# Logic-network scoring of gathered embeddings with NOT, AND and OR layers

A Trainium2 kernel in raw Bass, and a series of changes to it. Each change is traced through the code, then its result is given.

The kernel gathers embedding rows, turns them on `pe`, and splits the operands of its `products` calls into an fp16 high and low part, so that each of those products is three matmuls accumulated in PSUM. Three hardware loops over four blocks of 512 rows run in turn: a NOT phase that stores rows to `t_rows`, an AND phase that stores partial sums to `and_dram`, and an OR phase that adds the top layers and writes `out`. `pe` does turns and products, `act` the activations and high parts, `dve` the low parts, scales and running sums, `pool` the gathers and cross-partition maxima, and `sp` most loads and stores. The engines run independently, and only counted semaphores order them: `mm_full`, `act_freed` and `dve_freed` for the four `mm` banks, `turned` and `taken` for `tp`, `tl_full` and `tl_freed` for `tl`, and completion semaphores for the DMAs.

## The inputs

The reference program's inputs, by name, type and shape:

~~~text
dense_ctx: float32 [2048, 16]
ids: int32 [2048, 8]
tbl_0: float32 [1250, 1024]
tbl_1: float32 [1000, 1024]
tbl_2: float32 [1250, 1024]
tbl_3: float32 [12500, 1024]
tbl_4: float32 [1000, 1024]
tbl_5: float32 [1250, 1024]
tbl_6: float32 [12500, 1024]
tbl_7: float32 [1250, 1024]
W_top1: float32 [1040, 512]
b_top1: float32 [512]
W_top2: float32 [512, 256]
b_top2: float32 [256]
W_top3: float32 [256, 1]
L0_rec_Wn1: float32 [1024, 1024]
L0_rec_bn1: float32 [1024]
L0_rec_Wn2: float32 [1024, 1024]
L0_rec_bn2: float32 [1024]
L0_rec_Wa1: float32 [2048, 1024]
L0_rec_ba1: float32 [1024]
L0_rec_Wa2: float32 [1024, 1024]
L0_rec_ba2: float32 [1024]
L0_rec_Wo1: float32 [2048, 1024]
L0_rec_bo1: float32 [1024]
L0_rec_Wo2: float32 [1024, 1024]
L0_rec_bo2: float32 [1024]
L0_rec_not_idx: int32 [2]
L0_rec_and_pairs: int32 [2, 2]
L0_rec_or_pairs: int32 [1, 2]
~~~

## The kernel

This version passes the check below. Parts that the changes do not touch are left out, as marked.

~~~python
from contextlib import ExitStack
import numpy as np
import concourse.bass as bass
from concourse import mybir
B, F, H = 2048, 8, 1024
D, M1, M2 = 16, 512, 256
TABLE_ROWS = [1250, 1000, 1250, 12500, 1000, 1250, 12500, 1250]
TABLE_START = [sum(TABLE_ROWS[:f]) for f in range(F)]
ALL_ROWS = sum(TABLE_ROWS)
NOTS, AND_PAIRS, OR_PAIRS = 2, 2, 1
P = 128
KT = H // P
MT1, MT2 = M1 // P, M2 // P
BLOCK = 512
BLOCKS = B // BLOCK
RT = BLOCK // P
TILES = B // P
HALF = H // 2
SLOTS = 2 * (AND_PAIRS + OR_PAIRS)
C_NOT = 0
C_PX = C_NOT + NOTS
C_PT = C_PX + SLOTS
C_ALL = C_PT + SLOTS
COLS = C_ALL + F
SKIP = 1 << 20
K_FIELD, K_START, K_LAST, K_ROW, K_IDENT = 0, F, 2 * F, 3 * F, 3 * F + TILES
K_COLS = K_IDENT + P
# ... lines 28 to 31 left out
S_COLS = S_W3 + MT2
RING = 4
G_FOLD = 2 * KT
G_NOT = NOTS * 2 * KT
G_AND = AND_PAIRS * KT + MT1
G_OR = KT + 2 * MT1
# ... lines 38 to 40 left out
R_NOT, R_AND, R_OR = NOTS * RT, 2 * AND_PAIRS * RT, 3 * RT
R0_NOT = RT
R0_AND = R0_NOT + BLOCKS * R_NOT + 2 * RT
R0_OR = R0_AND + BLOCKS * R_AND
T_OR = MT1 + MT2 + 1
T_STORES = 16 * (1 + BLOCKS * NOTS * RT // 2)
R_STORES = 16 * (1 + BLOCKS * RT // 2)
SEEN = F * RT
SEEN_FIRST = 6
SPLIT_NOT = 1 + BLOCKS * NOTS * KT
SPLIT_AND = SPLIT_NOT + BLOCKS * AND_PAIRS * KT
PAIR_SLICES, SLICE = 2 * KT, 2 * H
IN_N2, IN_FA, IN_FO, IN_WT = KT, 2 * KT, 2 * KT + KT // 2, 3 * KT
X_BN1, X_BA1, X_BO1, X_N1, X_N2, X_FA, X_FO, X_WT, X_ROW, X_JOB, X_ALL = 0, 1, 2, 3, 4, 5, 6, 7, 8, 10, 12
U_N1, U_N2, U_FA, U_FO, U_WT, U_X, U_H, U_ALL, U_RA, U_RO, U_REM, U_JOB = 0, 1, 2, 3, 4, 5, 7, 9, 10, 11, 12, 13
V_NOT1, V_NOT2, V_TOPA, V_TOPO, V_TOPR, V_BOUND = 0, 2, 4, 5, 6, 7
EXPONENT = 0x7F800000
LEAST = 2.0 ** -46
NOT_STEPS = NOTS * 34
def build(nc, table, ids, fields, consts, smalls, bn2, wn1, wn2, pair_w, w2ta, w2to, wt1, wt1d,
          wt2, dense_t, out):
    fp32, fp16, i32 = mybir.dt.float32, mybir.dt.float16, mybir.dt.int32
    ALU, ACT, AX = mybir.AluOpType, mybir.ActivationFunctionType, mybir.AxisListType
    MAX = bass.bass_isa.ReduceOp.max
    ctx = ExitStack()
    with ctx:
        def sb(name, shape, dt=fp32):
            return ctx.enter_context(nc.sbuf_tensor(name, shape, dt))
        def sem(name):
            return ctx.enter_context(nc.semaphore(name))
        def dram(name, shape, dt=fp32):
            return nc.dram_tensor(name, shape, dt, kind="Internal").ap()
# ... lines 73 to 79 left out
        W = sb("W", [P, 16 * 2 * H], fp16)
        X = sb("X", [P, 4, 2, KT, BLOCK], fp16)
# ... lines 82 to 116 left out
        def as_rows(slot):
            return X[:, slot, :, :, :].rearrange("p h k n -> p (h k n)").bitcast(fp32)
# ... lines 119 to 136 left out
        mm = ctx.enter_context(nc.psum_tensor("mm", [P, RING, BLOCK], fp32))
        tp = ctx.enter_context(nc.psum_tensor("tp", [P, 2, BLOCK], fp32))
        tl = ctx.enter_context(nc.psum_tensor("tl", [P, 2, BLOCK], fp32))
# ... lines 140 to 184 left out
        def _(sp):
# ... lines 186 to 191 left out
            for n in range(G_FOLD):
                if n >= RING:
                    sp.wait_ge(mm_full, n - RING + 1)
                w = w2ta if n < KT else w2to
                sp.dma_start(fold_w[:, n % RING, :, :].rearrange("p k m -> p (k m)"), w[n % KT]).then_inc(fold_in[n % RING], 16)
                if n == 1:
                    sp.dma_start(W[:, 0:KT * 2 * H].bitcast(fp32), wn1).then_inc(wn1_in, 16)
                if n == RING:
                    sp.dma_start(W[:, KT * 2 * H:2 * KT * 2 * H].bitcast(fp32), wn2).then_inc(wn2_in, 16)
                    sp.dma_start(bnb, bn2.partition_broadcast(P)).then_inc(bn2_in, 16)
                    for q, s in enumerate(t_stored + [and_out, y_out, job_stored] + rem_stored):
                        sp.dma_start(token[q:q + 1, :], consts[0:1, 0:P]).then_inc(s, 16)
            sp.wait_ge(lo_done, IN_FO + KT // 2)
            sp.dma_start(fo_split, X[:, 3, :, :, :].rearrange("p h k n -> p (h k n)")).then_inc(fo_out, 16)
            sp.wait_ge(fo_out, 16)
            sp.wait_ge(lo_done, IN_WT + KT // 2)
            sp.dma_start(wt_split, Wt[:, :]).then_inc(wt_out, 16)
            def job_load(i, c):
                sp.wait_ge(job_lo, i * 4 + (c + 1))
                sp.dma_start(job_in_f, pair_w[bass.ds(i * 4 + c, 1), :, :].rearrange("a p n -> (a p) n")).then_inc(job_read, 16)
            def job_store(i, c):
                sp.wait_ge(job_lo, i * 4 + (c + 2))
                sp.dma_start(pair_split[bass.ds(i * 4 + c, 1), :, :].rearrange("a p n -> (a p) n"),
                             job_out.rearrange("p h n -> p (h n)")).then_inc(job_stored, 16)
            def rem_store(i, t):
                sp.wait_ge(seen_done, i * SEEN + (1 + (t + 1) * F))
                sp.dma_start(rem_rows[bass.ds(i * BLOCK + t * P, P), :], rem_acc[:, t % 2, :]).then_inc(rem_stored[t % 2], 16)
            with sp.Fori(0, BLOCKS) as i:
                for j in range(NOTS):
                    job_load(i, 2 * j)
                    job_store(i, 2 * j)
                    job_load(i, 2 * j + 1)
                    for bt in range(RT):
                        if bt == 1:
                            rem_store(i, 2 * j)
                        if bt == 2:
                            job_store(i, 2 * j + 1)
                        g = G0_NOT + j * 2 * KT + KT + 2 * bt + 1
                        sp.wait_ge(act_freed, i * G_NOT + (g + 1))
                        sp.dma_start(t_rows[bass.ds(i * BLOCK + (j * B + bt * P), P), :],
                                     t_out[:, bt % 2, :]).then_inc(t_stored[bt % 2], 16)
                    rem_store(i, 2 * j + 1)
            sp.wait_ge(job_stored, 16 * (1 + PAIR_SLICES))
            def pair_slice(m, q):
                sp.dma_start(W_pair[:, m, :, :].rearrange("p h n -> p (h n)"), pair_split[q]).then_inc(slice_in[m], 16)
            for m in range(KT):
                if m < KT // 2:
                    g = G0_NOT + (BLOCKS - 1) * G_NOT + 2 * KT + 2 * m + 1
                else:
                    g = G0_AND - 1
                    if m == KT // 2:
                        for n in range(2 * RT):
                            sp.wait_ge(first_in[n], 32)
                sp.wait_ge(mm_full, g + 1)
                pair_slice(m, m)
            sp.wait_ge(wt_out, 16)
            for s in range(2):
                sp.wait_ge(t_stored[s], T_STORES)
                sp.wait_ge(rem_stored[s], R_STORES)
            sp.dma_start(Wt[:, :], wt_split).then_inc(wt_back, 16)
            for m in range(KT):
                sp.wait_ge(mm_full, G0_AND + (BLOCKS - 1) * G_AND + KT + m + 1)
                pair_slice(m, KT + m)
            sp.wait_ge(mm_full, G0_OR - MT1)
            def rem_load(i, t):
                sp.wait_ge(turned[1], i * R_OR + (R0_OR - 2 * RT if t == 0 else R0_OR + t))
                sp.dma_start(rem_sum, rem_rows[bass.ds(i * BLOCK + t * P, P), :]).then_inc(rem_in, 16)
                sp.wait_ge(rem_summed, i * RT + (t + 1))
                for j in range(NOTS):
                    sp.dma_start(rem_t[j], t_rows[bass.ds(i * BLOCK + (j * B + t * P), P), :]).then_inc(rem_t_in[j], 16)
            with sp.Fori(0, BLOCKS) as i:
                rem_load(i, 0)
                sp.wait_ge(and_out, 16 * (1 + BLOCKS))
                sp.wait_ge(tl_full, i * T_OR + 1)
                sp.wait_ge(y_out, i * 16 + 16)
                sp.sem_inc(sp_holds, 1)
                sp.dma_start(dens, dense_t[:, bass.ds(i * BLOCK, BLOCK)]).then_inc(dense_in, 16)
                sp.dma_start(acc[:, :, :].rearrange("p m n -> p (m n)"), and_dram[bass.ds(i * P, P), :]).then_inc(and_in, 16)
                for t in range(1, RT):
                    rem_load(i, t)
                sp.wait_ge(y_ready, i + 2)
                sp.dma_start(out.rearrange("b o -> o b")[:, bass.ds(i * BLOCK, BLOCK)], acc[0:1, 0, :]).then_inc(y_out, 16)
            sp.wait_ge(y_out, 16 * (1 + BLOCKS))
        @block.gpsimd
        def _(pool):
            def hold(what, value):
                pool.wait_ge(what, value)
                pool.sem_inc(pool_holds, 1)
            def gather(dst, source, bound, index):
                return pool.indirect_dma_start(dst, None, source, bass.IndirectOffsetOnAxis(ap=index, axis=0),
                                               bounds_check=bound, oob_is_err=False)
            def pair_row(tile, slot, buf, n, i=None, per=0):
                gather(rows[:, buf, :], table, ALL_ROWS - 1,
                       stage[:, tile // RT, tile % RT, C_PX + slot:C_PX + slot + 1]).then_inc(x_in[buf], 16)
                hold(x_in[buf], 16 * (n + 1) if i is None else i * per + 16 * (n + 1))
                gather(rows[:, buf, :], t_rows, NOTS * B - 1,
                       stage[:, tile // RT, tile % RT, C_PT + slot:C_PT + slot + 1]).then_inc(row_in[buf], 16)
            def over_partitions(c, n, asked, i=None, per=0):
                hold(max_asked, asked if i is None else i * per + asked)
                pool.partition_all_reduce(all_max[:, c:c + n], part_max[:, c:c + n], channels=P,
                                          reduce_op=MAX).then_inc(max_known, 1)
            hold(idx_ready, 1)
            for t in range(RT):
                gather(not_rows[:, t, :], table, ALL_ROWS - 1, idx[:, t, C_NOT:C_NOT + 1]).then_inc(not_in[t], 16)
            over_partitions(X_BN1, 4, 1)
            over_partitions(X_N2, 1, 2)
# ... lines 298 to 300 left out
            with pool.Fori(0, BLOCKS) as i:
                for t in range(RT):
                    hold(not_in[t], i * (16 * NOTS) + 16)
                hold(seen_done, i * SEEN + 1)
                pool.tensor_copy(stage[:, 0, :, :], idx[:, bass.ds(i * RT, RT), :]).then_inc(staged, 1)
                pool.tensor_copy(stage[:, 1, :, :], idx[:, bass.ds(i * RT + RT, RT), :]).then_inc(staged, 1)
                hold(staged, i * 2 + 2)
                for j in range(NOTS):
                    asked = 5 + 3 * j
                    for t in range(RT):
                        hold(turned[1], i * R_NOT + (j * RT + t + 1))
                        gather(not_rows[:, t, :], table, ALL_ROWS - 1,
                               stage[:, j, t, C_NOT + 1 - j:C_NOT + 2 - j]).then_inc(not_in[t], 16)
                    if j == 0:
                        hold(lo_done, IN_WT + KT // 2)
# ... lines 316 to 321 left out
                        if n < 2:
                            hold(seen_done, i * SEEN + 1)
                        else:
                            hold(seen_done, i * SEEN + n)
                        gather(seen[n % 2], table, ALL_ROWS - 1,
                               stage[:, 0, t, C_ALL + f:C_ALL + f + 1]).then_inc(seen_in[n % 2], 16)
            hold(job_stored, 16 * (1 + PAIR_SLICES))
            for n in list(range(RT, 2 * RT)) + list(range(RT)):
                if n < RT:
                    hold(turned[1], R0_AND - 3 * RT + n + 1)
                gather(first_rows[n], table, ALL_ROWS - 1,
                       idx[:, n % RT, C_PX + n // RT:C_PX + n // RT + 1]).then_inc(first_in[n], 16)
            over_partitions(X_ALL, 1, 5 + 3 * NOTS * BLOCKS + 1)
            for s in range(2):
                hold(t_stored[s], T_STORES)
            for n in range(2 * RT):
                hold(first_in[n], 16)
                gather(first_rows[n], t_rows, NOTS * B - 1,
                       idx[:, n % RT, C_PT + n // RT:C_PT + n // RT + 1]).then_inc(first_in[n], 16)
            with pool.Fori(0, BLOCKS) as i:
                hold(turned[1], i * R_AND + R0_AND)
                pool.tensor_copy(stage[:, 0, :, :], idx[:, bass.ds(i * RT, RT), :]).then_inc(staged, 1)
                pool.tensor_copy(stage[:, 1, :, :], idx[:, bass.ds(i * RT + RT, RT), :]).then_inc(staged, 1)
                hold(staged, i * 2 + (2 * BLOCKS + 2))
                for n in range(R_AND):
# ... lines 347 to 351 left out
            with pool.Fori(0, BLOCKS) as i:
                for s in range(2):
                    hold(row_in[s], i * (16 * RT) + 16 * used)
                pool.tensor_copy(stage[:, 0, :, :], idx[:, bass.ds(i * RT, RT), :]).then_inc(staged, 1)
                pool.tensor_copy(stage[:, 1, :, :], idx[:, bass.ds(i * RT + RT, RT), :]).then_inc(staged, 1)
                hold(staged, i * 2 + (4 * BLOCKS + 2))
                for n in range(2 * RT):
# ... lines 359 to 361 left out
        def _(pe):
            pe.wait_ge(consts_in, 16)
            pe.wait_ge(wt_in, 16)
            def turn(src, r, i=None, per=0):
                for h in range(2):
                    if i is not None or r:
                        pe.wait_ge(taken[h], r if i is None else i * per + r)
                    for k in range(KT // 2):
                        kk = h * (KT // 2) + k
                        last = pe.transpose(tp[:, h, k * P:(k + 1) * P], src[:, kk * P:(kk + 1) * P], ident)
                    last.then_inc(turned[h], 1)
            def products(bank, pairs):
                n = 0
                for a, b in pairs:
                    for pa, pb in ((0, 0), (0, 1), (1, 0)):
                        last = pe.matmul(bank, a(pa), b(pb), start=(n == 0), stop=(n == 3 * len(pairs) - 1))
                        n += 1
                return last
# ... lines 380 to 397 left out
            with pe.Fori(0, BLOCKS) as i:
                for j in range(NOTS):
# ... lines 400 to 411 left out
                    for bt in range(RT):
# ... lines 413 to 416 left out
                        for nh in range(2):
                            g = G0_NOT + j * 2 * KT + KT + 2 * bt + nh
                            pe.wait_ge(act_freed, i * G_NOT + (g - RING + 1))
                            products(mm[:, g % RING, :],
                                     [(lambda h, k=k: Hb[:, h, k, bt * P:(bt + 1) * P],
                                       lambda h, k=k: W_not[:, KT + k, h, nh * HALF:(nh + 1) * HALF])
                                      for k in range(KT)]).then_inc(mm_full, 1)
            def pair_group(bank, m, s0):
                return products(mm[:, bank, :],
                                [(lambda h, k=k: W_pair[:, m, h, k * P:(k + 1) * P],
                                  lambda h, k=k: X[:, s0 + k // KT, h, k % KT, :]) for k in range(2 * KT)])
            def top_group(bank, m, weights, x):
                return products(mm[:, bank, :],
                                [(lambda h, k=k: weights[:, k // 2, h, (k % 2) * M1 + m * P:(k % 2) * M1 + (m + 1) * P],
                                  lambda h, k=k: x[:, h, k, :]) for k in range(KT)])
            for n in range(2 * RT):
                pe.wait_ge(first_in[n], 32)
                turn(first_rows[n], R0_AND - 2 * RT + n)
            with pe.Fori(0, BLOCKS) as i:
                for pair in range(AND_PAIRS):
                    for h in range(2):
                        pe.wait_ge(taken[h], i * R_AND + (R0_AND + pair * 2 * RT))
                    for m in range(KT):
                        g = G0_AND + pair * KT + m
                        pe.wait_ge(slice_in[m], 16)
                        pe.wait_ge(act_freed, i * G_AND + (g - RING + 1))
                        pair_group(g % RING, m, 2 * pair).then_inc(mm_full, 1)
                        n = pair * 2 * RT + m
                        pe.wait_ge(row_in[n % 2], i * (16 * R_AND // 2) + 16 * (n // 2 + 1))
                        turn(rows[:, n % 2, :], R0_AND + n, i, R_AND)
                pe.wait_ge(h_split, i * (2 * KT) + (SPLIT_NOT + 2 * KT))
                for m in range(MT1):
                    g = G0_AND + AND_PAIRS * KT + m
                    pe.wait_ge(act_freed, i * G_AND + (g - RING + 1))
                    top_group(g % RING, m, Fs, Hb).then_inc(mm_full, 1)
            used = BLOCKS * R_AND // 2
            pe.wait_ge(act_freed, G0_OR)
            with pe.Fori(0, BLOCKS) as i:
                for h in range(2):
                    pe.wait_ge(taken[h], i * R_OR + R0_OR)
                for m in range(KT):
                    pe.wait_ge(slice_in[m], 32)
                    if m < RING:
                        pe.wait_ge(dve_freed, i * (2 * MT1) + (MT1 + m + 1))
                    else:
                        pe.wait_ge(act_freed, i * KT + (G0_OR + m - RING + 1))
                    pair_group(m % RING, m, 0).then_inc(mm_full, 1)
                    if m % 2:
                        pe.wait_ge(rem_summed, i * RT + (m // 2 + 2))
                        turn(rem_sum, R0_OR + m // 2, i, R_OR)
                pe.wait_ge(h_split, i * KT + (SPLIT_AND + KT))
                for h in range(2):
                    pe.wait_ge(taken[h], i * R_OR + (R0_OR + RT))
                pe.wait_ge(dense_in, i * 16 + 16)
                pe.wait_ge(top_in, 32)
                pe.wait_ge(fo_in, 16)
                pe.wait_ge(wt_back, 16)
                for m in range(MT1):
                    for q, (weights, x) in enumerate(((Fs, Hb), (Ts, X[:, 2, :, :, :]))):
                        n = 2 * m + q
                        if n < RING:
                            pe.wait_ge(act_freed, i * KT + (G0_OR + KT - RING + n + 1))
                        else:
                            pe.wait_ge(dve_freed, i * (2 * MT1) + (2 * MT1 + n - RING + 1))
                        top_group(n % RING, m, weights, x).then_inc(mm_full, 1)
                        if q:
                            pe.wait_ge(tl_freed, i * T_OR + max(m, 1))
                            pe.matmul(tl[:, m % 2, :], wt1ds[:, m * P:(m + 1) * P], dens,
                                      start=True, stop=True).then_inc(tl_full, 1)
                        pe.wait_ge(row_in[n % 2], i * (16 * RT) + 16 * (used + n // 2 + 1))
                        turn(rows[:, n % 2, :], R0_OR + RT + n, i, R_OR)
                pe.wait_ge(h1_ready, i * MT1 + MT1)
                for m in range(MT2):
                    pe.wait_ge(tl_freed, i * T_OR + (MT1 + m))
                    for k in range(MT1):
                        last = pe.matmul(tl[:, m % 2, :], wt2s[:, k, m * P:(m + 1) * P], acc[:, k, :],
                                         start=(k == 0), stop=(k == MT1 - 1))
                    last.then_inc(tl_full, 1)
                pe.wait_ge(tl_freed, i * T_OR + (MT1 + MT2 + 1))
                for k in range(MT2):
                    last = pe.matmul(tl[0:1, 0, :], small[:, S_W3 + k:S_W3 + k + 1], tmp[:, k, :],
                                     start=(k == 0), stop=(k == MT2 - 1))
                last.then_inc(tl_full, 1)
        @block.scalar
        def _(act):
            A = nc.scalar.activation
            def take(r, slot, t, scale, i=None, per=0):
                for h in range(2):
                    act.wait_ge(turned[h], (r if i is None else i * per + r) + 1)
                    A(X[:, slot, 0, h * KT // 2:(h + 1) * KT // 2, t * P:(t + 1) * P],
                      tp[:, h, :].rearrange("p (k b) -> p k b", k=KT // 2),
                      ACT.Copy, scale=up[:, scale:scale + 1]).then_inc(high[h], 1)
            def fold_out(n):
                act.wait_ge(mm_full, n + 1)
                dst = F32[:, n, :] if n < KT else Fo32[:, n - KT, :]
                A(dst, mm[:, n % RING, :], ACT.Copy).then_inc(act_freed, 1)
            def split_in_place(n, hi, whole, scale, ready):
                act.wait_ge(scaled, ready)
                if n >= 2:
                    act.wait_ge(lo_done, n - 1)
                A(copied[n % 2], whole, ACT.Copy).then_inc(copy_done, 1)
                act.wait_ge(copy_done, n + 1)
                A(hi, copied[n % 2], ACT.Copy, scale=up[:, scale:scale + 1]).then_inc(hi_done, 1)
            def slice_of(n):
                if n < IN_FA:
                    return W_not[:, n, 0, :], W_not[:, n, :, :].rearrange("p h n -> p (h n)").bitcast(fp32), \
                        (U_N1 if n < KT else U_N2), (1 if n < KT else 2)
                src, c, base, ready = ((Fs, U_FA, IN_FA, 3) if n < IN_FO else
                                       (Fos, U_FO, IN_FO, 5) if n < IN_WT else (Ts, U_WT, IN_WT, 5))
                v = src[:, n - base, :, :]
                return v[:, 0, :], v.rearrange("p h n -> p (h n)").bitcast(fp32), c, ready
            def split(n):
                hi, whole, scale, ready = slice_of(n)
                split_in_place(n, hi, whole, scale, ready)
            for n in range(RING):
                fold_out(n)
            for n in range(KT):
                split(2 * n)
                split(2 * n + 1)
                fold_out(RING + n)
            for n in range(RING):
                split(IN_FA + n)
                fold_out(RING + KT + n)
            act.wait_ge(slot_scaled, 1)
            for t in range(RT):
                take(t, 0, t, U_X)
            act.wait_ge(tl_full, 1)
            for n in range(IN_FO, IN_WT + KT // 2):
                split(n)
            act.wait_ge(fo_out, 16)
            def job(i, c):
                act.wait_ge(job_scaled, i * 4 + (c + 1))
                act.wait_ge(job_stored, i * 64 + 16 * (c + 1))
                A(job_out[:, 0, :], job_in_f, ACT.Copy,
                  scale=up[:, U_JOB + c % 2:U_JOB + c % 2 + 1]).then_inc(job_hi, 1)
            with act.Fori(0, BLOCKS) as i:
                for j in range(NOTS):
                    for m in range(KT):
                        g = G0_NOT + j * 2 * KT + m
                        act.wait_ge(mm_full, i * G_NOT + (g + 1))
                        act.wait_ge(h_split, i * (NOTS * KT) + max(j * KT + m, 1))
                        for dst in (Hb[:, 0, m, :], tmp[:, m % 2, :]):
                            last = A(dst, mm[:, g % RING, :], ACT.Relu, bias=b_not[:, j, m:m + 1],
                                     scale=u[:, V_NOT1 + j:V_NOT1 + j + 1])
                        last.then_inc(act_freed, 1)
                        if m == 4:
                            job(i, 2 * j)
                    act.wait_ge(slot_scaled, i * NOTS + (j + 2))
                    for bt in range(RT):
                        take(R0_NOT + j * RT + bt, 1 - j, bt, U_X + 1 - j, i, R_NOT)
                        act.wait_ge(t_stored[bt % 2], i * (16 * NOTS * RT // 2) + 16 * (1 + j * RT // 2 + bt // 2))
                        for nh in range(2):
                            g = G0_NOT + j * 2 * KT + KT + 2 * bt + nh
                            act.wait_ge(biased, i * (NOTS * KT) + (j * KT + 2 * bt + nh + 1))
                            A(t_out[:, bt % 2, nh * HALF:(nh + 1) * HALF], mm[:, g % RING, :],
                              ACT.Tanh).then_inc(act_freed, 1)
                        if bt == 1:
                            job(i, 2 * j + 1)
            for s in range(2):
                act.wait_ge(t_stored[s], T_STORES)
            act.wait_ge(scaled, 6)
            for n in range(2 * RT):
                take(R0_AND - 2 * RT + n, n // RT, n % RT, U_ALL)
            act.wait_ge(scaled, 7)
            with act.Fori(0, BLOCKS) as i:
                for pair in range(AND_PAIRS):
                    for m in range(KT):
                        g = G0_AND + pair * KT + m
                        act.wait_ge(mm_full, i * G_AND + (g + 1))
                        act.wait_ge(h_split, i * (2 * KT) + (SPLIT_NOT + pair * KT + m - 1))
                        dsts = ((Hb[:, 0, m, :],) if pair == 0 else ()) + (tmp[:, m % 2, :],)
                        for dst in dsts:
                            last = A(dst, mm[:, g % RING, :], ACT.Relu, bias=b_pair[:, 0, m:m + 1],
                                     scale=u_pair[:, m:m + 1])
                        last.then_inc(act_freed, 1)
                        n = pair * 2 * RT + m
                        take(R0_AND + n, 2 * (1 - pair) + m // RT, m % RT, U_ALL, i, R_AND)
                act.wait_ge(and_out, i * 16 + 16)
                for m in range(MT1):
                    g = G0_AND + AND_PAIRS * KT + m
                    act.wait_ge(mm_full, i * G_AND + (g + 1))
                    A(acc[:, m, :], mm[:, g % RING, :], ACT.Copy,
                      scale=u[:, V_TOPA:V_TOPA + 1]).then_inc(act_freed, 1)
                act.wait_ge(act_freed, i * G_AND + (G0_AND + G_AND))
                act.dma_start(and_dram[bass.ds(i * P, P), :],
                              acc[:, :, :].rearrange("p m n -> p (m n)")).then_inc(and_out, 16)
            act.dma_start(Fw[:, :], fo_split).then_inc(fo_in, 16)
            act.dma_start(wt2s, wt2.rearrange("p (k n) -> p k n", k=MT1)).then_inc(top_in, 16)
            act.dma_start(wt1ds, wt1d).then_inc(top_in, 16)
            with act.Fori(0, BLOCKS) as i:
                for m in range(KT):
                    act.wait_ge(mm_full, i * G_OR + (G0_OR + m + 1))
                    if m == 0:
                        act.wait_ge(y_ready, i + 1)
                    act.wait_ge(h_split, i * KT + (SPLIT_AND + m - 1))
                    for dst in (Hb[:, 0, m, :], tmp[:, m % 2, :]):
                        last = A(dst, mm[:, m % RING, :], ACT.Relu, bias=b_pair[:, 1, m:m + 1],
                                 scale=u_pair[:, KT + m:KT + m + 1])
                    last.then_inc(act_freed, 1)
                    if m % 2:
                        take(R0_OR + m // 2, 2, m // 2, U_REM, i, R_OR)
                for m in range(MT1):
                    for n in (2 * m, 2 * m + 1):
                        take(R0_OR + RT + n, n // RT, n % RT, U_ALL, i, R_OR)
                    act.wait_ge(tl_freed, i * T_OR + (m + 2))
                    A(acc[:, m, :], acc[:, m, :], ACT.Relu, bias=c1[:, m:m + 1]).then_inc(h1_ready, 1)
                for m in range(MT2):
                    act.wait_ge(tl_full, i * T_OR + (1 + MT1 + m + 1))
                    A(tmp[:, m, :], tl[:, m % 2, :], ACT.Relu,
                      bias=small[:, S_T2 + m:S_T2 + m + 1]).then_inc(tl_freed, 1)
                act.wait_ge(tl_full, i * T_OR + (1 + T_OR))
                A(acc[0:1, 0, :], tl[0:1, 0, :], ACT.Copy).then_inc(y_ready, 1)
                act.wait_ge(y_ready, i + 2)
                act.sem_inc(tl_freed, 1)
        @block.vector
        def _(dve):
            V = nc.vector
            steps = [0]
            def step(ins, i=None, per=0):
                steps[0] += 1
                ins.then_inc(dve_step, 1)
                dve.wait_ge(dve_step, steps[0] if i is None else i * per + steps[0])
            dve.sem_inc(dve_freed, 2 * MT1)
            dve.sem_inc(tl_freed, 1)
# ... lines 641 to 648 left out
            def scratch(*shape):
                n = int(np.prod(shape))
                v = scr[:, at[0]:at[0] + n]
                at[0] += n
                if len(shape) == 2:
                    v = v.rearrange("p (a b) -> p a b", a=shape[0])
                return v
            ids_i = scr[:, 0:TILES * F].bitcast(i32).rearrange("p (t f) -> p t f", f=F)
            fields_i = scr[:, TILES * F:TILES * F + F].bitcast(i32)
            Q = NOTS + SLOTS
# ... lines 659 to 668 left out
            def over_tiles(v, n):
                return v.unsqueeze(1).to_broadcast([P, TILES, n])
# ... lines 671 to 699 left out
            def masked(cols, n, rows_ap, mask):
                dst = idxf[:, :, cols:cols + n]
                step(V.tensor_scalar(dst, rows_ap, -float(SKIP), None, ALU.add))
                step(V.tensor_tensor(dst, dst, over_tiles(mask, n), ALU.mult))
                step(V.tensor_scalar(dst, dst, float(SKIP), None, ALU.add))
# ... lines 705 to 730 left out
            def largest(dst, src):
                return V.tensor_reduce(dst, src, AX.X, ALU.max, apply_absolute_value=True)
            def col(t, c):
                return t[:, c:c + 1]
            def scale_from(c, value, i=None, per=0):
                step(V.tensor_scalar(col(down, c), value, LEAST, None, ALU.max), i, per)
                step(V.tensor_scalar(col(down, c).bitcast(i32), col(down, c).bitcast(i32), EXPONENT, None,
                                     ALU.bitwise_and), i, per)
                step(V.tensor_scalar(col(down, c), col(down, c), 2.0 ** -14, None, ALU.mult), i, per)
                step(V.reciprocal(col(up, c), col(down, c)), i, per)
            def sized(c, slices):
                for n, v in enumerate(slices):
                    largest(col(piece, n), v).then_inc(dve_step, 1)
                    steps[0] += 1
                dve.wait_ge(dve_step, steps[0])
                step(V.tensor_reduce(col(part_max, c), piece[:, 0:len(slices)], AX.X, ALU.max))
            def ask():
                asked[0] += 1
                dve.sem_inc(max_asked, 1)
            def f32_slices(v, n):
                return [v[:, s, :, :].rearrange("p h n -> p (h n)").bitcast(fp32) for s in n]
            def split_scale(n):
                return U_N1 if n < IN_N2 else U_N2 if n < IN_FA else U_FA if n < IN_FO else U_FO if n < IN_WT else U_WT
            def lo_in_place(n, v):
                dve.wait_ge(hi_done, n + 1)
                V.scalar_tensor_tensor(out=v[:, 1, :], in0=copied[n % 2], scalar=col(up, split_scale(n)), in1=v[:, 0, :],
                                       op0=ALU.mult, op1=ALU.subtract).then_inc(lo_done, 1)
# ... lines 758 to 772 left out
            def slot_scales(j, i=None, per=0):
                scale_from(U_X + j, col(all_max, X_ROW + j), i, per)
                bound = col(piece, 15)
                step(V.scalar_tensor_tensor(out=bound, in0=col(all_max, X_ROW + j), scalar=col(u, V_BOUND),
                                            in1=col(all_max, X_BN1), op0=ALU.mult, op1=ALU.add), i, per)
                scale_from(U_H + j, bound, i, per)
                step(V.tensor_scalar(b_not[:, j, :], small[:, S_N1:S_N1 + KT], col(up, U_H + j), None, ALU.mult), i, per)
                step(V.scalar_tensor_tensor(out=col(u, V_NOT1 + j), in0=col(up, U_H + j), scalar=col(down, U_X + j),
                                            in1=col(down, U_N1), op0=ALU.mult, op1=ALU.mult), i, per)
                step(V.tensor_tensor(col(u, V_NOT2 + j), col(down, U_H + j), col(down, U_N2), ALU.mult), i, per)
                dve.sem_inc(slot_scaled, 1)
# ... lines 784 to 799 left out
            def take(r, slot, t, scale, i=None, per=0):
                for h in range(2):
                    half = slice(h * KT // 2, (h + 1) * KT // 2)
                    dve.wait_ge(high[h], (r if i is None else i * per + r) + 1)
                    V.scalar_tensor_tensor(out=X[:, slot, 1, half, t * P:(t + 1) * P],
                                           in0=tp[:, h, :].rearrange("p (k b) -> p k b", k=KT // 2),
                                           scalar=col(up, scale),
                                           in1=X[:, slot, 0, half, t * P:(t + 1) * P],
                                           op0=ALU.mult, op1=ALU.subtract).then_inc(taken[h], 1)
# ... lines 809 to 828 left out
            def hidden_lo(m, count, i, per):
                dve.wait_ge(act_freed, i * per + count)
                V.tensor_tensor(Hb[:, 1, m, :], tmp[:, m % 2, :], Hb[:, 0, m, :], ALU.subtract).then_inc(h_split, 1)
            def see(i, n):
                dve.wait_ge(seen_in[n % 2], i * (16 * SEEN // 2) + 16 * (n // 2 + 1))
                largest(col(piece, n % (SEEN // NOTS)) if n % (SEEN // NOTS) < 15 else col(field_run, 1),
                        seen[n % 2])
                t, f = n // F, n % F
                total = rem_acc[:, t % 2, :]
                if f == 0:
                    dve.wait_ge(rem_stored[t % 2], i * (16 * RT // 2) + 16 * (1 + t // 2))
                    V.tensor_scalar(total, seen[n % 2], col(rem_w, f), None, ALU.mult).then_inc(seen_done, 1)
                else:
                    dve.wait_ge(seen_done, i * SEEN + (n + 1))
                    V.scalar_tensor_tensor(out=total, in0=seen[n % 2], scalar=col(rem_w, f), in1=total,
                                           op0=ALU.mult, op1=ALU.add).then_inc(seen_done, 1)
            base = steps[0]
            PER = NOT_STEPS
            with dve.Fori(0, BLOCKS) as i:
                for j in range(NOTS):
                    def ask_for(k):
                        dve.sem_inc(max_asked, 1)
                    def known(k):
                        dve.wait_ge(max_known, i * (3 * NOTS) + (5 + 3 * j + k + 1))
                    def job_max(c):
                        dve.wait_ge(job_read, i * 64 + 16 * (c + 1))
                        step(largest(col(part_max, X_JOB + c % 2), job_in_f), i, PER)
                        ask_for(2 * (c % 2))
                    def job_scale(c):
                        known(2 * (c % 2))
                        scale_from(U_JOB + c % 2, col(all_max, X_JOB + c % 2), i, PER)
                        step(V.tensor_copy(slice_max[:, bass.ds(i * 4 + c, 1)], col(all_max, X_JOB + c % 2)), i, PER)
                        step(V.tensor_copy(slice_down[:, bass.ds(i * 4 + c, 1)], col(down, U_JOB + c % 2)), i, PER)
                        dve.sem_inc(job_scaled, 1)
                    def job_rest(c):
                        dve.wait_ge(job_hi, i * 4 + (c + 1))
                        V.scalar_tensor_tensor(out=job_out[:, 1, :], in0=job_in_f, scalar=col(up, U_JOB + c % 2),
                                               in1=job_out[:, 0, :], op0=ALU.mult, op1=ALU.subtract).then_inc(job_lo, 1)
                    for m in range(KT):
                        hidden_lo(m, G0_NOT + j * 2 * KT + m + 1, i, G_NOT)
                        if m == 2:
                            job_max(2 * j)
                        if m == 3:
                            job_scale(2 * j)
                        if m == 4:
                            job_rest(2 * j)
                        if m in (0, 1, 3, 5):
                            t = (0, 1, 3, 5).index(m)
                            dve.wait_ge(not_in[t], i * (16 * NOTS) + 16 * (j + 2))
                            step(largest(col(rowmax, t), not_rows[:, t, :]), i, PER)
                        if m == 5:
                            step(V.tensor_reduce(col(part_max, X_ROW + 1 - j), rowmax[:, 0:RT], AX.X, ALU.max), i, PER)
                            ask_for(1)
                        if m == 6:
                            known(1)
                            slot_scales(1 - j, i, PER)
                        if m < SEEN_FIRST:
                            see(i, j * (SEEN // NOTS) + m)
                    for bt in range(RT):
                        take(R0_NOT + j * RT + bt, 1 - j, bt, U_X + 1 - j, i, R_NOT)
                        if bt == 2:
                            job_rest(2 * j + 1)
                        for nh in range(2):
                            g = G0_NOT + j * 2 * KT + KT + 2 * bt + nh
                            dve.wait_ge(mm_full, i * G_NOT + (g + 1))
                            V.scalar_tensor_tensor(out=mm[:, g % RING, :], in0=mm[:, g % RING, :],
                                                   scalar=col(u, V_NOT2 + j), in1=bnb[:, nh * HALF:(nh + 1) * HALF],
                                                   op0=ALU.mult, op1=ALU.add).then_inc(biased, 1)
                            see(i, j * (SEEN // NOTS) + SEEN_FIRST + 2 * bt + nh + (bt == 3))
                        if bt == 0:
                            job_max(2 * j + 1)
                        if bt == 1:
                            job_scale(2 * j + 1)
                        if bt >= 2:
                            see(i, j * (SEEN // NOTS) + (12 if bt == 2 else 15))
                    dve.wait_ge(seen_done, i * SEEN + (1 + (j + 1) * (SEEN // NOTS)))
                    step(V.tensor_reduce(col(part_max, X_ALL), piece[:, 0:SEEN // NOTS - 1], AX.X, ALU.max), i, PER)
                    step(V.tensor_tensor(col(part_max, X_ALL), col(part_max, X_ALL), col(field_run, 1), ALU.max), i, PER)
                    step(V.tensor_tensor(col(field_run, 0), col(field_run, 0), col(part_max, X_ALL), ALU.max), i, PER)
            assert steps[0] - base == NOT_STEPS, steps[0] - base
            steps[0] = base + BLOCKS * NOT_STEPS
# ... lines 910 to 932 left out
            with dve.Fori(0, BLOCKS) as i:
                for pair in range(AND_PAIRS):
                    for m in range(KT):
# ... lines 936 to 938 left out
                        else:
                            t, p0 = tmp[:, m % 2, :], 3 * m
                            dve.wait_ge(act_freed, i * G_AND + (g + 1))
                            V.tensor_tensor(t, t, Hb[:, 0, m, :], ALU.add).then_inc(pair_step, 1)
                            dve.wait_ge(pair_step, i * (3 * KT) + (p0 + 1))
# ... lines 944 to 982 left out
def weight_slices(w):
    k, m = w.shape
    return np.ascontiguousarray(w.reshape(k // P, P, m // P, P).transpose(2, 1, 0, 3)).reshape(m // P, P, k)
def by_partition(w):
    k, n = w.shape
    return np.ascontiguousarray(w.reshape(k // P, P, n).transpose(1, 0, 2)).reshape(P, k // P * n)
def kernel(**inputs):
# ... lines 990 to 1021 left out
    args = {k: nc.dram_tensor(f"in_{k}", v.shape, mybir.dt.from_np(v.dtype), kind="ExternalInput").ap()
            for k, v in data.items()}
    y = nc.dram_tensor("y", (B, 1), mybir.dt.float32, kind="ExternalOutput").ap()
# ... lines 1025 to 1028 left out
~~~

## The check

Each version is built for the chip and then run in the instruction-level simulator with its race detector on. The run must end, and the outputs must be finite and agree with the reference within bounds. A version can fail by a data race (a PSUM bank conflict among them), a semaphore race, a deadlock, NaN or inf, wrong values, a read of memory that it has not written, or a refusal by the build. The simulator fills memory that was never written with NaN and refuses most reads of bytes that still belong to an earlier tile.

## Change 1, to the kernel above

~~~diff
--- before.py
+++ after.py
@@ -449,8 +449,14 @@
                     g = G0_AND + AND_PAIRS * KT + m
                     pe.wait_ge(act_freed, i * G_AND + (g - RING + 1))
                     top_group(g % RING, m, Fs, Hb).then_inc(mm_full, 1)
-            used = BLOCKS * R_AND // 2
+            used = RT + BLOCKS * R_AND // 2
+            for n in range(2 * RT):
+                pe.wait_ge(row_in[n % 2], 16 * (used + n // 2 + 1))
+                turn(rows[:, n % 2, :], R0_OR - 2 * RT + n)
             pe.wait_ge(act_freed, G0_OR)
+            pe.wait_ge(fo_in, 16)
+            pe.wait_ge(top_in, 32)
+            pe.wait_ge(wt_back, 16)
             with pe.Fori(0, BLOCKS) as i:
                 for h in range(2):
                     pe.wait_ge(taken[h], i * R_OR + R0_OR)
@@ -468,9 +474,6 @@
                 for h in range(2):
                     pe.wait_ge(taken[h], i * R_OR + (R0_OR + RT))
                 pe.wait_ge(dense_in, i * 16 + 16)
-                pe.wait_ge(top_in, 32)
-                pe.wait_ge(fo_in, 16)
-                pe.wait_ge(wt_back, 16)
                 for m in range(MT1):
                     for q, (weights, x) in enumerate(((Fs, Hb), (Ts, X[:, 2, :, :, :]))):
                         n = 2 * m + q
@@ -479,11 +482,11 @@
                         else:
                             pe.wait_ge(dve_freed, i * (2 * MT1) + (2 * MT1 + n - RING + 1))
                         top_group(n % RING, m, weights, x).then_inc(mm_full, 1)
-                        if q:
-                            pe.wait_ge(tl_freed, i * T_OR + max(m, 1))
-                            pe.matmul(tl[:, m % 2, :], wt1ds[:, m * P:(m + 1) * P], dens,
-                                      start=True, stop=True).then_inc(tl_full, 1)
-                        pe.wait_ge(row_in[n % 2], i * (16 * RT) + 16 * (used + n // 2 + 1))
+                    pe.wait_ge(tl_freed, i * T_OR + max(m, 1))
+                    pe.matmul(tl[:, m % 2, :], wt1ds[:, m * P:(m + 1) * P], dens,
+                              start=True, stop=True).then_inc(tl_full, 1)
+                    for n in (2 * m, 2 * m + 1):
+                        pe.wait_ge(row_in[n % 2], i * (16 * RT) + 16 * (used + RT + n // 2 + 1))
                         turn(rows[:, n % 2, :], R0_OR + RT + n, i, R_OR)
                 pe.wait_ge(h1_ready, i * MT1 + MT1)
                 for m in range(MT2):
@@ -531,12 +534,14 @@
             for n in range(RING):
                 fold_out(n)
             for n in range(KT):
-                split(2 * n)
-                split(2 * n + 1)
+                split(n)
                 fold_out(RING + n)
-            for n in range(RING):
-                split(IN_FA + n)
-                fold_out(RING + KT + n)
+            for n in range(KT):
+                split(KT + n)
+                if n < RING:
+                    fold_out(RING + KT + n)
+            for n in range(IN_FA, IN_FO):
+                split(n)
             act.wait_ge(slot_scaled, 1)
             for t in range(RT):
                 take(t, 0, t, U_X)
@@ -559,8 +564,8 @@
                             last = A(dst, mm[:, g % RING, :], ACT.Relu, bias=b_not[:, j, m:m + 1],
                                      scale=u[:, V_NOT1 + j:V_NOT1 + j + 1])
                         last.then_inc(act_freed, 1)
-                        if m == 4:
-                            job(i, 2 * j)
+                        if m in (2, 5):
+                            job(i, 2 * j + m // 3)
                     act.wait_ge(slot_scaled, i * NOTS + (j + 2))
                     for bt in range(RT):
                         take(R0_NOT + j * RT + bt, 1 - j, bt, U_X + 1 - j, i, R_NOT)
~~~

This change adds a run of `turn` calls on `rows` before the last `pe` loop, hoists three waits, reorders that loop's `tl` matmuls and the `act` splits, and issues two `job` calls inside the `m` loop. Two things are to be checked: whether every added `turn` has its gather on `row_in` and its `take`, and whether `job_scaled` reaches each `job`'s count without later `act` work.

In block 3 the AND loop's last eight `take` calls on `act` carry the numbers 100 to 107. The added turns reuse them: `R0_OR - 2 * RT + n` is 100 to 107, so their `taken` waits are met. Their `row_in` waits, though, ask for `16 * 37` to `16 * 40`, counts that in the starting kernel belong to the gathers of OR block 1, and the diff adds no gather on `pool` and no `take` on `act`. That is a fault, but it lies behind the NOT and AND loops.

In block 0 `act` now calls `job(i, 0)` at `m == 2`, just after `act_freed` reaches `G0_NOT + 3`. The call waits for `job_scaled` at 1. `dve` raises it at the end of `job_scale(2 * j)`, which runs at `m == 3` behind `hidden_lo`, and that `hidden_lo` waits for `act_freed` at `G0_NOT + 4`.

The missing count comes from `act`'s activations of `m == 3`, which stand behind the `job` call. `act` waits for `dve` and `dve` for `act`. `pe`, whose four `mm` banks are freed through `act_freed`, stops as well, long before the added turns.

Verdict: it deadlocks.

Result: the version deadlocked.

~~~text
DeadlockException: Deadlock detected!
simulate(): machine quiescent with 41 timeline(s) still parked — deadlock:
  core 0 I-1735: parked on DeviceAcquire { device: Engine { engine: PE, component: WAIT_STAGE }, role: OTHER, parts: DeviceParts { mask: 65535, mode: 0 } }
  core 0 I-1735: parked on SemWait { wait: SyncWait { sync_type: semaphore, id: 175, ant_name: Some("act_freed"), wait_mode: sem_ge_reg, wait_value: None, wait_reg: Some("PE_tmp_1732") }, receive_overhead_ns: 29 }
  core 0 I-1736: parked on DeviceAcquire { device: Engine { engine: PE, component: WAIT_STAGE }, role: OTHER, parts: DeviceParts { mask: 65535, mode: 0 } }
  core 0 I-1737: parked on DeviceAcquire { device: Engine { engine: PE, component: WAIT_STAGE }, role: OTHER, parts: DeviceParts { mask: 65535, mode: 0 } }
[cut]
~~~

## Change 2, to the kernel above

This one passes the check and is taken as given; a later change starts from it.

~~~diff
--- before.py
+++ after.py
@@ -872,11 +872,10 @@
                             job_scale(2 * j)
                         if m == 4:
                             job_rest(2 * j)
-                        if m in (0, 1, 3, 5):
-                            t = (0, 1, 3, 5).index(m)
-                            dve.wait_ge(not_in[t], i * (16 * NOTS) + 16 * (j + 2))
-                            step(largest(col(rowmax, t), not_rows[:, t, :]), i, PER)
                         if m == 5:
+                            for t in range(RT):
+                                dve.wait_ge(not_in[t], i * (16 * NOTS) + 16 * (j + 2))
+                                step(largest(col(rowmax, t), not_rows[:, t, :]), i, PER)
                             step(V.tensor_reduce(col(part_max, X_ROW + 1 - j), rowmax[:, 0:RT], AX.X, ALU.max), i, PER)
                             ask_for(1)
                         if m == 6:
~~~

## Change 3, on top of change 2

This one passes the check and is taken as given; some later changes start from it.

~~~diff
--- before.py
+++ after.py
@@ -46,7 +46,6 @@
 T_STORES = 16 * (1 + BLOCKS * NOTS * RT // 2)
 R_STORES = 16 * (1 + BLOCKS * RT // 2)
 SEEN = F * RT
-SEEN_FIRST = 6
 SPLIT_NOT = 1 + BLOCKS * NOTS * KT
 SPLIT_AND = SPLIT_NOT + BLOCKS * AND_PAIRS * KT
 PAIR_SLICES, SLICE = 2 * KT, 2 * H
@@ -239,20 +238,25 @@
                     g = G0_NOT + (BLOCKS - 1) * G_NOT + 2 * KT + 2 * m + 1
                 else:
                     g = G0_AND - 1
-                    if m == KT // 2:
-                        for n in range(2 * RT):
-                            sp.wait_ge(first_in[n], 32)
                 sp.wait_ge(mm_full, g + 1)
                 pair_slice(m, m)
+            with sp.Fori(0, BLOCKS) as i:
+                sp.wait_ge(act_freed, i * G_AND + (G0_AND + G_AND))
+                sp.dma_start(and_dram[bass.ds(i * P, P), :],
+                             acc[:, :, :].rearrange("p m n -> p (m n)")).then_inc(and_out, 16)
+            for m in range(KT):
+                sp.wait_ge(mm_full, G0_AND + (BLOCKS - 1) * G_AND + KT + m + 1)
+                pair_slice(m, KT + m)
+            sp.wait_ge(mm_full, G0_OR)
+            sp.dma_start(Fw[:, :], fo_split).then_inc(fo_in, 16)
             sp.wait_ge(wt_out, 16)
             for s in range(2):
                 sp.wait_ge(t_stored[s], T_STORES)
                 sp.wait_ge(rem_stored[s], R_STORES)
             sp.dma_start(Wt[:, :], wt_split).then_inc(wt_back, 16)
-            for m in range(KT):
-                sp.wait_ge(mm_full, G0_AND + (BLOCKS - 1) * G_AND + KT + m + 1)
-                pair_slice(m, KT + m)
-            sp.wait_ge(mm_full, G0_OR - MT1)
+            sp.dma_start(wt2s, wt2.rearrange("p (k n) -> p k n", k=MT1)).then_inc(top_in, 16)
+            sp.dma_start(wt1ds, wt1d).then_inc(top_in, 16)
+            sp.wait_ge(and_out, 16 * (1 + BLOCKS))
             def rem_load(i, t):
                 sp.wait_ge(turned[1], i * R_OR + (R0_OR - 2 * RT if t == 0 else R0_OR + t))
                 sp.dma_start(rem_sum, rem_rows[bass.ds(i * BLOCK + t * P, P), :]).then_inc(rem_in, 16)
@@ -261,7 +265,6 @@
                     sp.dma_start(rem_t[j], t_rows[bass.ds(i * BLOCK + (j * B + t * P), P), :]).then_inc(rem_t_in[j], 16)
             with sp.Fori(0, BLOCKS) as i:
                 rem_load(i, 0)
-                sp.wait_ge(and_out, 16 * (1 + BLOCKS))
                 sp.wait_ge(tl_full, i * T_OR + 1)
                 sp.wait_ge(y_out, i * 16 + 16)
                 sp.sem_inc(sp_holds, 1)
@@ -325,13 +328,14 @@
                             hold(seen_done, i * SEEN + n)
                         gather(seen[n % 2], table, ALL_ROWS - 1,
                                stage[:, 0, t, C_ALL + f:C_ALL + f + 1]).then_inc(seen_in[n % 2], 16)
-            hold(job_stored, 16 * (1 + PAIR_SLICES))
-            for n in list(range(RT, 2 * RT)) + list(range(RT)):
+            for n in range(2 * RT):
                 if n < RT:
                     hold(turned[1], R0_AND - 3 * RT + n + 1)
+                if n == RT:
+                    over_partitions(X_ALL, 1, 5 + 3 * NOTS * BLOCKS + 1)
+                    hold(job_stored, 16 * (1 + PAIR_SLICES))
                 gather(first_rows[n], table, ALL_ROWS - 1,
                        idx[:, n % RT, C_PX + n // RT:C_PX + n // RT + 1]).then_inc(first_in[n], 16)
-            over_partitions(X_ALL, 1, 5 + 3 * NOTS * BLOCKS + 1)
             for s in range(2):
                 hold(t_stored[s], T_STORES)
             for n in range(2 * RT):
@@ -570,7 +574,7 @@
                             act.wait_ge(biased, i * (NOTS * KT) + (j * KT + 2 * bt + nh + 1))
                             A(t_out[:, bt % 2, nh * HALF:(nh + 1) * HALF], mm[:, g % RING, :],
                               ACT.Tanh).then_inc(act_freed, 1)
-                        if bt == 1:
+                        if bt == 0:
                             job(i, 2 * j + 1)
             for s in range(2):
                 act.wait_ge(t_stored[s], T_STORES)
@@ -597,12 +601,6 @@
                     act.wait_ge(mm_full, i * G_AND + (g + 1))
                     A(acc[:, m, :], mm[:, g % RING, :], ACT.Copy,
                       scale=u[:, V_TOPA:V_TOPA + 1]).then_inc(act_freed, 1)
-                act.wait_ge(act_freed, i * G_AND + (G0_AND + G_AND))
-                act.dma_start(and_dram[bass.ds(i * P, P), :],
-                              acc[:, :, :].rearrange("p m n -> p (m n)")).then_inc(and_out, 16)
-            act.dma_start(Fw[:, :], fo_split).then_inc(fo_in, 16)
-            act.dma_start(wt2s, wt2.rearrange("p (k n) -> p k n", k=MT1)).then_inc(top_in, 16)
-            act.dma_start(wt1ds, wt1d).then_inc(top_in, 16)
             with act.Fori(0, BLOCKS) as i:
                 for m in range(KT):
                     act.wait_ge(mm_full, i * G_OR + (G0_OR + m + 1))
@@ -881,11 +879,12 @@
                         if m == 6:
                             known(1)
                             slot_scales(1 - j, i, PER)
-                        if m < SEEN_FIRST:
-                            see(i, j * (SEEN // NOTS) + m)
+                        if m == KT - 1:
+                            job_max(2 * j + 1)
+                        see(i, j * (SEEN // NOTS) + m)
                     for bt in range(RT):
                         take(R0_NOT + j * RT + bt, 1 - j, bt, U_X + 1 - j, i, R_NOT)
-                        if bt == 2:
+                        if bt == 1:
                             job_rest(2 * j + 1)
                         for nh in range(2):
                             g = G0_NOT + j * 2 * KT + KT + 2 * bt + nh
@@ -893,13 +892,9 @@
                             V.scalar_tensor_tensor(out=mm[:, g % RING, :], in0=mm[:, g % RING, :],
                                                    scalar=col(u, V_NOT2 + j), in1=bnb[:, nh * HALF:(nh + 1) * HALF],
                                                    op0=ALU.mult, op1=ALU.add).then_inc(biased, 1)
-                            see(i, j * (SEEN // NOTS) + SEEN_FIRST + 2 * bt + nh + (bt == 3))
+                            see(i, j * (SEEN // NOTS) + KT + 2 * bt + nh)
                         if bt == 0:
-                            job_max(2 * j + 1)
-                        if bt == 1:
                             job_scale(2 * j + 1)
-                        if bt >= 2:
-                            see(i, j * (SEEN // NOTS) + (12 if bt == 2 else 15))
                     dve.wait_ge(seen_done, i * SEEN + (1 + (j + 1) * (SEEN // NOTS)))
                     step(V.tensor_reduce(col(part_max, X_ALL), piece[:, 0:SEEN // NOTS - 1], AX.X, ALU.max), i, PER)
                     step(V.tensor_tensor(col(part_max, X_ALL), col(part_max, X_ALL), col(field_run, 1), ALU.max), i, PER)
~~~

## Change 4, on top of change 3

~~~diff
--- before.py
+++ after.py
@@ -220,10 +220,9 @@
                     job_load(i, 2 * j)
                     job_store(i, 2 * j)
                     job_load(i, 2 * j + 1)
+                    rem_store(i, 2 * j)
                     for bt in range(RT):
                         if bt == 1:
-                            rem_store(i, 2 * j)
-                        if bt == 2:
                             job_store(i, 2 * j + 1)
                         g = G0_NOT + j * 2 * KT + KT + 2 * bt + 1
                         sp.wait_ge(act_freed, i * G_NOT + (g + 1))
@@ -574,7 +573,7 @@
                             act.wait_ge(biased, i * (NOTS * KT) + (j * KT + 2 * bt + nh + 1))
                             A(t_out[:, bt % 2, nh * HALF:(nh + 1) * HALF], mm[:, g % RING, :],
                               ACT.Tanh).then_inc(act_freed, 1)
-                        if bt == 0:
+                        if bt == 1:
                             job(i, 2 * j + 1)
             for s in range(2):
                 act.wait_ge(t_stored[s], T_STORES)
~~~

This change issues `rem_store(i, 2 * j)` and `job_store(i, 2 * j + 1)` earlier on `sp`, and calls `job(i, 2 * j + 1)` on `act` at `bt == 1`. Two things are to be checked: whether `rem_store` gets its `seen_done` count without a later `sp` instruction, and whether the `job_hi` awaited by `job_rest(2 * j + 1)` can come without a `biased` increment that follows that wait.

`rem_store(i, 2 * j)` waits for `seen_done` at `i * SEEN + 16 * j + 9`. `dve` calls `see(i, j * (SEEN // NOTS) + m)` for all eight `m`, and with the starting count of 1 the eighth brings exactly that value. Before it, `job_max(2 * j + 1)` needs `job_read`, raised by `job_load(i, 2 * j + 1)`, which stands ahead of `rem_store` on `sp`. This place needs no later `sp` instruction.

In block 0 with `j` of 0, `dve` raises `biased` to 2 at `bt == 0` and gives the second `job_scaled`. At `bt == 1` it finishes `take` and enters `job_rest(1)`, which waits for `job_hi` at 2; the job at `m == 4` gave 1. `act` now calls `job(i, 1)` only after the two Tanh calls of `bt == 1`, and the first of those waits for `biased` at 3.

That third count is raised by the `V.scalar_tensor_tensor` that stands behind `job_rest(1)` on `dve`. `act` cannot give `job_hi` before `biased` 3, and `dve` cannot give `biased` 3 before `job_hi`. `pe` then parks on `taken`, and `sp` on the `job_lo` of `job_store`.

Verdict: it deadlocks.

Result: the version deadlocked.

~~~text
DeadlockException: Deadlock detected!
simulate(): machine quiescent with 24 timeline(s) still parked — deadlock:
  core 0 I-1984: parked on DeviceAcquire { device: Engine { engine: PE, component: WAIT_STAGE }, role: OTHER, parts: DeviceParts { mask: 65535, mode: 0 } }
  core 0 I-1984: parked on SemWait { wait: SyncWait { sync_type: semaphore, id: 184, ant_name: Some("taken_a"), wait_mode: sem_ge_reg, wait_value: None, wait_reg: Some("PE_tmp_1981") }, receive_overhead_ns: 29 }
  core 0 I-1985: parked on DeviceAcquire { device: Engine { engine: PE, component: WAIT_STAGE }, role: OTHER, parts: DeviceParts { mask: 65535, mode: 0 } }
  core 0 I-1986: parked on DeviceAcquire { device: Engine { engine: PE, component: WAIT_STAGE }, role: OTHER, parts: DeviceParts { mask: 65535, mode: 0 } }
[cut]
~~~

## Change 5, to the kernel above

~~~diff
--- before.py
+++ after.py
@@ -239,11 +239,17 @@
                     g = G0_NOT + (BLOCKS - 1) * G_NOT + 2 * KT + 2 * m + 1
                 else:
                     g = G0_AND - 1
-                    if m == KT // 2:
-                        for n in range(2 * RT):
-                            sp.wait_ge(first_in[n], 32)
                 sp.wait_ge(mm_full, g + 1)
                 pair_slice(m, m)
+            with sp.Fori(0, BLOCKS) as i:
+                sp.wait_ge(act_freed, i * G_AND + (G0_AND + G_AND))
+                sp.dma_start(and_dram[bass.ds(i * P, P), :],
+                             acc[:, :, :].rearrange("p m n -> p (m n)")).then_inc(and_out, 16)
+            for m in range(KT):
+                sp.wait_ge(mm_full, G0_AND + (BLOCKS - 1) * G_AND + KT + m + 1)
+                pair_slice(m, KT + m)
+            sp.wait_ge(mm_full, G0_OR)
+            sp.dma_start(Fw[:, :], fo_split).then_inc(fo_in, 16)
             sp.wait_ge(wt_out, 16)
             for s in range(2):
                 sp.wait_ge(t_stored[s], T_STORES)
~~~

This change drops the `first_in` waits on `sp` and adds there a loop of `and_dram` stores, a loop of `pair_slice(m, KT + m)` and a load of `Fw`. Two things are to be checked: whether each `and_out` count that `act` awaits covers all reads of `acc` before its rewrite, and whether no `pair_slice` load writes a `W_pair` slice that `pe` may still read.

`act` keeps its own store: after `act_freed` at `i * G_AND + (G0_AND + G_AND)` it issues `act.dma_start(and_dram[bass.ds(i * P, P), :], ...)`. The added `sp` loop waits for the same count and stores the same `acc` to the same 128 rows. `and_out` stands at 16 from its token, each store adds 16, and neither waits for the other. The Trainium skill's DMA page states that only a wait on the first DMA's completion semaphore orders a second. In block 0 two unordered writes meet in `and_dram`, a data race.

While `acc` stands, both carry the same bytes. A second fault follows: in block 1 `act` awaits 32, which one store alone supplies, and the other may still read `acc` during the rewrite. That is a block later, so `and_dram` is met first.

The added `pair_slice(m, KT + m)` waits for `pe`'s last AND product from slice `m`. The old loop remains, though, and loads each slice again after `slice_in[m]` at 32 has let `pe` read it. That too lies behind block 0.

Verdict: it fails with a data race.

Result: the version failed with a data race.

~~~text
RaceCondition: Single-core race (core 0)
WRITE(and_dram) without proper synchronization with prior op WRITE(and_dram) that updates and_out to 32, but this WRITE only waited on and_out >= 16. Both are SDMA packets (numbered per (queue, engine) ring, over the whole run, in the order their producers registered them): prior is packets on HWDGE queue of Activation (qActDynamicHW) engines 0,1,2,3,4,5,6,7,8,9,10,11,12,13,14,15 (#0 on engine 0); current is packets on HWDGE queue of SP (qSPDynamicHW) engines 0,1,2,3,4,5,6,7,8,9,10,11,12,13,14,15 (#121 on engine 0): different DMA queues, and nothing but a waited semaphore orders packets across [cut]
[cut]
~~~

## Change 6, on top of change 3

~~~diff
--- before.py
+++ after.py
@@ -220,10 +220,9 @@
                     job_load(i, 2 * j)
                     job_store(i, 2 * j)
                     job_load(i, 2 * j + 1)
+                    rem_store(i, 2 * j)
                     for bt in range(RT):
                         if bt == 1:
-                            rem_store(i, 2 * j)
-                        if bt == 2:
                             job_store(i, 2 * j + 1)
                         g = G0_NOT + j * 2 * KT + KT + 2 * bt + 1
                         sp.wait_ge(act_freed, i * G_NOT + (g + 1))
@@ -870,10 +869,11 @@
                             job_scale(2 * j)
                         if m == 4:
                             job_rest(2 * j)
+                        if m in (0, 1, 3, 5):
+                            t = (0, 1, 3, 5).index(m)
+                            dve.wait_ge(not_in[t], i * (16 * NOTS) + 16 * (j + 2))
+                            step(largest(col(rowmax, t), not_rows[:, t, :]), i, PER)
                         if m == 5:
-                            for t in range(RT):
-                                dve.wait_ge(not_in[t], i * (16 * NOTS) + 16 * (j + 2))
-                                step(largest(col(rowmax, t), not_rows[:, t, :]), i, PER)
                             step(V.tensor_reduce(col(part_max, X_ROW + 1 - j), rowmax[:, 0:RT], AX.X, ALU.max), i, PER)
                             ask_for(1)
                         if m == 6:
~~~

This change issues `rem_store(i, 2 * j)` and `job_store(i, 2 * j + 1)` earlier on `sp`, and spreads the `largest` reductions of `not_rows` over `m` of 0, 1, 3 and 5. Two things are to be checked: whether each `not_in` count can be reached while `dve` holds back its later `hidden_lo` and `see` calls, and whether `rem_store` gets its `seen_done` count without later `sp` work.

Let `k = 2 * i + j`. The gather that brings `not_in[t]` to `16 * (k + 2)` holds `turned[1]` at `4 * k + t + 1`. `dve` reaches the first reduction after `hidden_lo` of `m == 0`, which waits for an `act` activation of this pass. `act` got there after its `take` calls up to number `4 * k + 3`, each of which waited for `turned` at its number plus one, so all four holds are met. `pool`'s earlier `seen_done` holds ask at most `i * SEEN + 15` before pass 1 and `i * SEEN + 1` at a block's start, counts from finished passes. No `not_in` count needs a `hidden_lo` or `see` that `dve` holds back.

`rem_store(i, 2 * j)` waits for `seen_done` at `i * SEEN + 16 * j + 9`, which the eight `see` calls of the `m` loop give on top of the starting 1. They need `rem_stored[0]` from earlier passes and, for `job_max(2 * j + 1)` at `m == 7`, the `job_load(i, 2 * j + 1)` ahead of it on `sp`. `job_store(i, 2 * j + 1)` needs `job_lo` from `job_rest`, whose `job_hi` `act` gives at `bt == 0`.

Verdict: it passes the check.

Result: the version passed the check.

## Change 7, on top of change 3

~~~diff
--- before.py
+++ after.py
@@ -220,10 +220,9 @@
                     job_load(i, 2 * j)
                     job_store(i, 2 * j)
                     job_load(i, 2 * j + 1)
+                    rem_store(i, 2 * j)
                     for bt in range(RT):
                         if bt == 1:
-                            rem_store(i, 2 * j)
-                        if bt == 2:
                             job_store(i, 2 * j + 1)
                         g = G0_NOT + j * 2 * KT + KT + 2 * bt + 1
                         sp.wait_ge(act_freed, i * G_NOT + (g + 1))
~~~

This change moves `rem_store(i, 2 * j)` on `sp` ahead of the `bt` loop and `job_store(i, 2 * j + 1)` from `bt == 2` to `bt == 1`. Two things are to be checked: whether `seen_done` reaches the count `rem_store` awaits before any `t_rows` store of that `j` is issued, and whether the awaited `job_lo` can come before the `bt == 1` store raises `t_stored`.

`rem_store(i, 2 * j)` waits for `seen_done` at `i * SEEN + (1 + (2 * j + 1) * F)`, that is `16 * j + 9` within the block. `dve` runs `see` for every `m`, and eight calls on top of `16 * j + 1` give that count inside the `m` loop. The first needs `rem_stored[0]` at `i * 32 + 16 * (1 + j)`, from earlier passes. The eighth stands behind `job_max(2 * j + 1)`, whose `job_load` precedes `rem_store` on `sp`. `act`'s `m` loop contains no `t_stored` wait, so no `t_rows` store of this `j` is required.

`job_store(i, 2 * j + 1)` waits for `job_lo` at `i * 4 + (2 * j + 3)`, raised by `job_rest(2 * j + 1)` at `dve`'s `bt == 1`. Its `job_hi` comes from `act`'s job at `bt == 0`, which needs `job_scaled` and `job_stored` from `job_store(i, 2 * j)`, already issued. `act`'s `take` of `bt == 1` precedes its `t_stored` wait, and that wait asks for `i * 64 + 16 * (1 + 2 * j)`, met by earlier passes. The first `act` wait to ask for the `bt == 1` store is that of `bt == 3`, so the count comes in time.

Verdict: it passes the check.

Result: the version passed the check.
